# A change to a kernel

A Trainium2 kernel in raw Bass. Each change is traced through the code before it is run; then its result is given, and at the end why.

## The inputs

From the reference program:

~~~python
kernel_name = 'mk_perceiver_d1_seqx_r2_0c1513'
~~~

The reference program's inputs, by name, type and shape:

~~~text
x: float32 [16, 64, 512]
ctx_1024: float32 [16, 512, 512]
L0_xattn_Wq: float32 [512, 512]
L0_xattn_bq: float32 [512]
L0_xattn_Wk: float32 [512, 512]
L0_xattn_bk: float32 [512]
L0_xattn_Wv: float32 [512, 512]
L0_xattn_bv: float32 [512]
L0_xattn_Wo: float32 [512, 512]
L0_xattn_bo: float32 [512]
L0_attn_Wqkvg: float32 [2048, 512]
L0_attn_bqkvg: float32 [2048]
L0_attn_wave_frequency: float32 [16]
L0_attn_wave_damping: float32 [16]
L0_attn_wave_phase: float32 [16]
L0_attn_field_coupling: float32 [16, 16]
L0_attn_Wout: float32 [512, 512]
L0_attn_bout: float32 [512]
L0_ffn_W1: float32 [2048, 512]
L0_ffn_b1: float32 [2048]
L0_ffn_W2: float32 [512, 2048]
L0_ffn_b2: float32 [512]
~~~

## The kernel

This version passes the check below. Parts that the changes do not touch are left out, as marked.

~~~python
from contextlib import ExitStack
from concourse import bass, mybir
F32 = mybir.dt.float32
F32R = mybir.dt.float32r
I8 = mybir.dt.int8
ALU = mybir.AluOpType
ACT = mybir.ActivationFunctionType
AX = mybir.AxisListType
P = 128
B, T, D = 16, 64, 512
S = 512
SC = S // P
# ... lines 13 to 17 left out
NT = B * T // P
DC = D // P
FC = FF // P
# ... lines 21 to 32 left out
def perceiver_kernel(nc, x, ctx, wq, wk, wv, woT, bo, wgT, bg, freq, damp, phase, coup, woutT, bout, w1T, w2T, b2,
                     small, out):
    st = ExitStack()
    with st:
        def sb(name, shape, dt=F32):
            return st.enter_context(nc.sbuf_tensor(name, shape, dt))
        def sem(name):
# ... lines 40 to 69 left out
        lag_lo = sb("lag_lo", [P, T], F32R)
        lag_none = sb("lag_none", [P, T])
# ... lines 72 to 74 left out
        ident = sb("ident", [P, P])
        ones = sb("ones", [P, 1])
        mask8 = sb("mask8", [P, E8])
        xn = sb("xn", [P, 2, D])
# ... lines 79 to 89 left out
        ctok = sb("ctok", [P, NT])
# ... lines 91 to 98 left out
        (ctxr,), (wgraw,), (wk_lo,), (qfT, conv), (wst,) = region(
            [("ctxr", [P, 4, SC, D], F32)],
            [("wgraw", [P, 4, DC, D], F32)],
            [("wk_lo", [P, DC, D], F32R)],
            [("qfT", [P, DC, B * T], F32), ("conv", [P, NT, D], F32)],
            [("wst", [P, 4, FF], F32)])
        (ctx2,), \
            (xn6, targ, tdec, habs, cpr, wpar, wtmp, cpl, tpos), \
            (wv_hi, wv_lo, wgq_lo), (toe_hi, toe_lo, _, woutraw), (wave_hi, wave_lo) = region(
            [("ctx2", [P, 4, SC, D], F32)],
# ... lines 109 to 111 left out
            [("wv_hi", [P, DC, D], F32R), ("wv_lo", [P, DC, D], F32R), ("wgq_lo", [P, DC, D], F32R)],
            [("toe_hi", [P, H, P], F32R), ("toe_lo", [P, H, P], F32R), ("apart", [P, DC, D], F32),
             ("woutraw", [P, DC, D], F32)],
            [("wave_hi", [P, DC, B * T], F32R), ("wave_lo", [P, DC, B * T], F32R)])
        (m1_hi, m1_lo), (mt, wk_hi), (wgq_hi,), (wout_hi, wout_lo) = region(
            [("m1_hi", [P, DC, D], F32R), ("m1_lo", [P, DC, D], F32R)],
            [("mt", [P, 4, S], F32), ("wk_hi", [P, DC, D], F32R)],
            [("wgq_hi", [P, DC, D], F32R)],
            [("wout_hi", [P, DC, D], F32R), ("wout_lo", [P, DC, D], F32R)])
        (wkraw, wqraw), (qT,), (wgg_hi, wgg_lo) = region(
            [("wkraw", [P, DC, D], F32), ("wqraw", [P, DC, D], F32)],
            [("qT", [P, DC, B * T], F32)],
            [("wgg_hi", [P, DC, D], F32R), ("wgg_lo", [P, DC, D], F32R)])
        ((wvo_hi, wvo_lo, s_t, work, prob, at, amsb, amt_hi, amt_lo),
# ... lines 126 to 128 left out
         (wab, turns, sum_k, sum_q, bias_x)) = region(
            [("wvo_hi", [P, DC, D], F32R), ("wvo_lo", [P, DC, D], F32R),
             ("s_t", [P, S], F32), ("work", [P, S], F32), ("prob", [P, S], F32), ("at", [P, 2, SC, T], F32),
# ... lines 132 to 140 left out
        bank = [st.enter_context(nc.psum_tensor(f"bank{n}", [P, 512], F32)) for n in range(8)]
        small_in, bo_in, wo_in, wv_in = map(sem, ("small_in", "bo_in", "wo_in", "wv_in"))
        wst_in = [sem(f"wst_in{n}") for n in range(3)]
        wab_in = [sem(f"wab_in{n}") for n in range(3)]
        wqk_in = [sem(f"wqk_in{n}") for n in range(DC)]
        x_in = [sem(f"x_in{n}") for n in range(4)]
        ctx_in = [sem(f"ctx_in{n}") for n in range(8)]
        kvb_in, wout_in, bout_in, b2_in, stored = map(sem, ("kvb_in", "wout_in", "bout_in", "b2_in", "stored"))
        wg_in = [sem(f"wg_in{n}") for n in range(4)]
        pool_step, dve_step = sem("pool_step"), sem("dve_step")
        consts, par_in, tpos_ok = sem("consts"), sem("par_in"), sem("tpos_ok")
        ln_stats, ln_var, ln_rstd, ln_ready, xn_turned, xt_hi_ok, xt_lo_ok = map(sem, (
            "ln_stats", "ln_var", "ln_rstd", "ln_ready", "xn_turned", "xt_hi_ok", "xt_lo_ok"))
        m1_ps, m1_hi_ok, m1_lo_ok, wvo_ps, wvo_hi_ok, wvo_lo_ok = map(sem, (
            "m1_ps", "m1_hi_ok", "m1_lo_ok", "wvo_ps", "wvo_hi_ok", "wvo_lo_ok"))
        sums_ok, sumq_ok, qbias_ps, qbias_ok, u_ps, ctok_sum, ctok_ok, xbias_ps, xbias_ok, xres_ok = map(sem, (
            "sums_ok", "sumq_ok", "qbias_ps", "qbias_ok", "u_ps", "ctok_sum", "ctok_ok", "xbias_ps", "xbias_ok",
            "xres_ok"))
        abs_ok, abssum_ps, scale_ok, scaled_ok, tern_ok = map(sem, (
            "abs_ok", "abssum_ps", "scale_ok", "scaled_ok", "tern_ok"))
        q_ps, q_ok = sem("q_ps"), sem("q_ok")
# ... lines 162 to 168 stand in the diff
            "prob_turned", "at_ok", "am_ps", "am_ok", "amt_ps", "amt_hi_ok", "amt_lo_ok",
            "att_ps", "x1_ok"))
        wg_hi_ok, wg_lo_ok = ([sem(f"wg_{part}_ok{n}") for n in range(4)] for part in ("hi", "lo"))
        k_ps, v_ps, kb_ok, kact_ok, kfeat_ok, vb_ok, dep_ok, dep_hi_ok, dep_lo_ok = map(sem, (
            "k_ps", "v_ps", "kb_ok", "kact_ok", "kfeat_ok", "vb_ok", "dep_ok", "dep_hi_ok", "dep_lo_ok"))
        wq_ps, qact_ok, qf_ok, wg_ps, gate_ok, qg_ok = map(sem, (
            "wq_ps", "qact_ok", "qf_ok", "wg_ps", "gate_ok", "qg_ok"))
        conv_odd_ok = sem("conv_odd_ok")
        toe_zero, toe_in, lag_ok, conv_ps, conv_ok, conv_turned, cvt_hi_ok, cvt_lo_ok, mixed, wave_ok, \
            wave_hi_ok, wave_lo_ok = map(sem, (
                "toe_zero", "toe_in", "lag_ok", "conv_ps", "conv_ok", "conv_turned", "cvt_hi_ok", "cvt_lo_ok",
                "mixed", "wave_ok", "wave_hi_ok", "wave_lo_ok"))
        wout_hi_ok, wout_lo_ok, bout_ok, out_ps, x2_ok, b2_ok = map(sem, (
            "wout_hi_ok", "wout_lo_ok", "bout_ok", "out_ps", "x2_ok", "b2_ok"))
        w1s_ok, w2s_ok, up_ps, gelu_ok, g_hi_ok, g_lo_ok, down_used, last_down, final_ok = map(sem, (
# ... lines 184 to 190 left out
        def token(t):
            return slice(t * P, t * P + P)
# ... lines 193 to 200 left out
        def ctx_tile(b):
            return (ctxr if b % 8 < 4 else ctx2)[:, b % 4, :, :]
        def w_chunk(k):
            q = k % 4
            return rows(w1T)[:, q, :] if k < 4 else rows(w2T)[:, 4 * q:4 * q + 4, :]
        def w_place(k, at):
            return at if k < 4 else at.rearrange("p (c n) -> p c n", c=4)
# ... lines 208 to 216 stand in the diff
            return 4 + t if t < 4 else t - 2
        def first_xn(t):
# ... lines 219 to 225 stand in the diff
        @block.sync
        def _(sp):
            def first_loads(o):
                sp.dma_start(wqraw[:, o, :], rows(wq)[:, o, :]).then_inc(wqk_in[o], 16)
# ... lines 230 to 248 left out
            for b in range(B):
                if b == 4:
                    sp.wait_ge(ctok_ok, 1)
                    sp.wait_ge(mix_ok, 1)
                    sp.wait_ge(norm_ok, 1)
                if b >= 8:
                    sp.wait_ge(am_ps, b // 2 - 3)
                sp.dma_start(ctx_tile(b), rows(ctx[b])).then_inc(ctx_in[b % 8], 16)
# ... lines 257 to 264 left out
                if b == 4:
                    sp.wait_ge(lag_ok, 2)
                    sp.wait_ge(tpos_ok, 5)
                    for m, part in enumerate((lag_hi, lag_lo)):
                        sp.dma_start(lags[m, :, T:2 * T], lag_none[0:H, :]).then_inc(lag_put, 16)
                        sp.dma_start(lags[m, :, 0:T], f(part[0:H, :])).then_inc(lag_put, 16)
            for n in range(4):
                sp.wait_ge(am_ps, 5 + n // 2)
# ... lines 273 to 285 left out
            for m, part in enumerate((toe_hi, toe_lo)):
                shifted = bass.AP(tensor=lags.tensor, offset=m * H * 2 * T, ap=[[1, T], [2 * T, H], [1, T]])
                for q in range(2):
                    sp.dma_start(f(part[q * T:q * T + T, :, (1 - q) * T:(1 - q) * T + T]),
# ... lines 290 to 298 left out
        def _(pool):
            steps = [0]
            def link(ins):
                steps[0] += 1
                ins.then_inc(pool_step, 1)
                pool.wait_ge(pool_step, steps[0])
            link(pool.memset(ident[:, :], 0.0))
            pool.affine_select(out=ident[:, :], in_=ident[:, :], compare_op=ALU.not_equal, fill=1.0, base=0,
# ... lines 307 to 315 left out
            pool.iota(tpos[:, NC:CT], pattern=[[1, 1]], base=T - 1, channel_multiplier=-1,
# ... lines 317 to 331 left out
                                   ALU.mult).then_inc(ln_rstd, 1)
            for t in range(NT):
                rstd(t)
            def attn_bias(t):
# ... lines 336 to 341 stand in the diff
                rstd(NT + t)
            pool.wait_ge(k_ps, NT)
            pool.wait_ge(v_ps, NT)
            for m, buf in enumerate((toe_hi, toe_lo)):
                for q in range(2):
                    if m or q:
                        pool.wait_ge(toe_zero, 2 * m + q)
                    pool.memset(f(buf[q * T:q * T + T, :, q * T:q * T + T]), 0.0).then_inc(toe_zero, 1)
# ... lines 350 to 379 left out
        def _(act):
            def ln_apply(n, t, to):
                act.wait_ge(ln_rstd, 2 * n + 2)
                act.activation(to, resid[:, t, :], ACT.Identity, bias=ln_nb[:, n:n + 1],
                               scale=ln_rs[:, n:n + 1]).then_inc(ln_ready, 1)
            def xt_part(n, t, src):
                act.wait_ge(xn_turned, n + 1)
                act.activation(xt_hi[:, :, token(t)], src[:, :].rearrange("p (c n) -> p c n", c=DC),
                               ACT.Copy).then_inc(xt_hi_ok, 1)
# ... lines 389 to 391 left out
            act.activation(cpl[0:H, :], cpl[0:H, :], ACT.Exp, bias=nmax[0:H, :], scale=1.0,
                           accum_out=rsum[0:H, :]).then_inc(cexp_ok, 1)
            def m1_hi_part(e):
                act.wait_ge(m1_ps, e + 1)
                act.activation(m1_hi[:, e, :], bank[e][:, :], ACT.Copy).then_inc(m1_hi_ok, 1)
            def wvo_hi_part(d):
                act.wait_ge(wvo_ps, d + 1)
                act.activation(wvo_hi[:, d, :], wvo_bank(d)[:, :], ACT.Copy).then_inc(wvo_hi_ok, 1)
# ... lines 400 to 402 left out
            def first_xt(ts):
                for t in ts:
                    xt_part(t, t, turn_bank(t))
            def q_part(n):
                d, h = q_piece(n)
                act.wait_ge(q_ps, n + 1)
                act.activation(qT[:, d, half(h)], q_bank(n)[:, :], ACT.Identity, bias=qbias[:, d:d + 1],
                               scale=1.0).then_inc(q_ok, 1)
# ... lines 411 to 435 left out
            act.activation(targ[:, :, :], targ[:, :, :], ACT.Sin, bias=half_pi[:, :], scale=-1.0).then_inc(cos_ok, 1)
# ... lines 437 to 440 left out
            abs_part(6)
            q_part(6)
            q_part(7)
# ... lines 444 to 454 stand in the diff
                    act.wait_ge(exp_ok, p)
# ... lines 456 to 462 stand in the diff
                if p:
                    act.wait_ge(prob_turned, p)
                act.activation(prob[:, :], s_t[:, :], ACT.Exp, bias=nmax[:, :], scale=SCALE).then_inc(exp_ok, 1)
            def at_part(p):
                act.wait_ge(prob_turned, p + 1)
                if p:
                    act.wait_ge(am_ps, p)
                act.activation(at[:, :, :, :], bank[4][:, :].rearrange("p (c b n) -> p b c n", c=SC, b=2),
                               ACT.Copy).then_inc(at_ok, 1)
            def am_part(p):
                act.wait_ge(am_ps, p + 1)
                if p:
                    act.wait_ge(amt_ps, p)
                act.activation(amsb[:, :], bank[5][:, :], ACT.Copy).then_inc(am_ok, 1)
            def amt_hi_part(p):
                act.wait_ge(amt_ps, p + 1)
                if p:
# ... lines 480 to 544 stand in the diff
                v = wst[:, wst_slot(k), :]
                act.activation(v, v, ACT.Copy, scale=winv[:, 2 + k // 4:3 + k // 4]).then_inc(scaled_ok, 1)
            for t in range(NT):
                act.wait_ge(kb_ok, t + 1)
                if t >= 2:
# ... lines 550 to 555 stand in the diff
                scale_part(t)
                act.wait_ge(dep_ok, t + 1)
                act.activation(dep_hi[:, t, :], xn[:, t % 2, :], ACT.Copy).then_inc(dep_hi_ok, 1)
# ... lines 559 to 561 left out
            for n in range(2 * DC):
                c, tokens = piece(n)
                act.wait_ge(wq_ps, n + 1)
                act.activation(qfT[:, c, tokens], bank[4 + n % 4][:, :], ACT.Relu, bias=bqg[:, 0, c:c + 1],
# ... lines 566 to 570 left out
                act.activation(xn[:, n % 2, :], bank[4 + n % 4][:, :], ACT.Exp, bias=bqg[:, 0, c:c + 1],
                               scale=1.0).then_inc(qact_ok, 1)
            act.wait_ge(tern_ok, 8)
            for h in range(0, H, 2):
                act.wait_ge(conv_ps, h + 1)
                act.activation(dep_view(conv, h), bank[h % 4][:, 0:256].rearrange("p (n c e) -> p n c e", n=NT, c=DC),
                               ACT.Copy).then_inc(conv_ok, 1)
            def ln3(t):
                n = 2 * NT + t
                if t >= 2:
                    act.wait_ge(xn_turned, n - 1)
                ln_apply(n, t, xn[:, t % 2, :])
            for n in range(2 * DC + 1):
                if n < 2 * DC:
# ... lines 585 to 588 left out
                    act.activation(gate[:, n % 2, :], bank[6 + n % 2][:, :], ACT.Sigmoid, bias=bqg[:, 1, c:c + 1],
# ... lines 590 to 593 left out
                    act.activation(cvt_hi[:, n % 2, :], bank[n % 2][:, :], ACT.Copy).then_inc(cvt_hi_ok, 1)
                if n:
                    c, tokens = piece(n - 1)
                    act.wait_ge(wave_ok, n)
                    act.activation(wave_hi[:, c, tokens], qfT[:, c, tokens], ACT.Copy).then_inc(wave_hi_ok, 1)
                if n == 0:
                    act.wait_ge(wout_in, 16)
                    act.wait_ge(wq_ps, 2 * DC)
                    act.activation(wout_hi[:, :, :], woutraw[:, :, :], ACT.Copy).then_inc(wout_hi_ok, 1)
# ... lines 603 to 607 left out
            for t in range(6):
                xt_part(2 * NT + t, t, bank[2 + t % 2])
                if t < 5:
                    ln3(t + 2)
            for n in range(2 * FC):
# ... lines 613 to 617 left out
                act.activation(g32[:, n % 2, :], bank[n % 2][:, :], ACT.Gelu, bias=b1c[:, n % FC:n % FC + 1],
                               scale=1.0).then_inc(gelu_ok, 1)
                if n < 2:
                    xt_part(2 * NT + 6 + n, 6 + n, bank[2 + n % 2])
        @block.vector
        def _(dve):
            steps = [0]
            def link(ins):
                steps[0] += 1
                ins.then_inc(dve_step, 1)
# ... lines 628 to 638 left out
            def xt_lo_part(n, t, src):
                dve.wait_ge(xt_hi_ok, n + 1)
                dve.tensor_tensor(xt_lo[:, :, token(t)], src[:, :].rearrange("p (c n) -> p c n", c=DC),
                                  f(xt_hi[:, :, token(t)]), ALU.subtract).then_inc(xt_lo_ok, 1)
# ... lines 643 to 711 left out
            def token_part(t):
                dve.wait_ge(u_ps, 1)
                if t != 6:
                    dve.wait_ge(ctok_sum, (t + 2) % NT)
                dve.scalar_tensor_tensor(out=sum_q[:, :], in0=bank[5][:, :], scalar=1.0, in1=first_xn(t),
                                         op0=ALU.mult, op1=ALU.mult, accum_out=ctok[:, t:t + 1]).then_inc(ctok_sum, 1)
# ... lines 718 to 723 left out
            def xbias_part():
                dve.wait_ge(xbias_ps, 1)
                dve.wait_ge(bo_in, 16)
                dve.wait_ge(ctok_sum, 2)
                dve.tensor_tensor(xn[:, 1, :], bias_x[:, :], bank[7][:, :], ALU.add).then_inc(xbias_ok, 1)
            def mix_part():
# ... lines 730 to 734 left out
                dve.tensor_tensor(mix_lo[:, :], cpr[:, :], f(mix_hi[:, :]), ALU.subtract).then_inc(mix_ok, 1)
# ... lines 736 to 750 left out
            def norm_part():
# ... lines 752 to 756 left out
                dve.tensor_tensor(klag[:, :], klag[:, :], rnorm[:, :], ALU.mult).then_inc(norm_ok, 1)
# ... lines 758 to 760 left out
            dve.wait_ge(ctok_sum, NT)
            dve.tensor_scalar(ctok[:, :], ctok[:, :], qbias[:, DC:DC + 1], None, ALU.add).then_inc(ctok_ok, 1)
            dve.wait_ge(ctok_ok, 1)
            def wvo_lo_part(d):
                dve.wait_ge(wvo_hi_ok, d + 1)
                dve.tensor_tensor(wvo_lo[:, d, :], wvo_bank(d)[:, :], f(wvo_hi[:, d, :]),
                                  ALU.subtract).then_inc(wvo_lo_ok, 1)
            def scales():
                dve.wait_ge(abssum_ps, 1)
                spread = bank[5][0:H, T:2 * T]
                dve.tensor_copy(lag_hi[0:H, :], spread).then_inc(lag_ok, 1)
                dve.wait_ge(lag_ok, 1)
                dve.tensor_tensor(lag_lo[0:H, :], spread, f(lag_hi[0:H, :]), ALU.subtract).then_inc(lag_ok, 1)
                link(dve.tensor_reduce(winv[:, 0:2], bank[5][:, 0:2 * DC].rearrange("p (n k) -> p n k", n=2), AX.X,
                                       ALU.add))
                link(dve.tensor_scalar(winv[:, 0:2], winv[:, 0:2], 1.0 / (FF * D), 1e-8, ALU.mult, ALU.max))
                dve.reciprocal(winv[:, 2:4], winv[:, 0:2]).then_inc(scale_ok, 1)
# ... lines 778 to 782 left out
            def split_lo(n, lo, hi, a=0, b=DC):
                for c in range(a, b):
                    dve.wait_ge(wg_hi_ok[n], c + 1)
                    dve.tensor_tensor(lo[:, c, :], wgraw[:, w_slot(n), c, :], f(hi[:, c, :]),
                                      ALU.subtract).then_inc(wg_lo_ok[n], 1)
            def add_att(p):
                dve.wait_ge(xres_ok, p + 1)
                dve.wait_ge(att_ps, p + 1)
                dve.wait_ge(rinv_ok, p + 1)
                dve.scalar_tensor_tensor(out=resid[:, p, :], in0=bank[6][:, :], scalar=rinv[:, p:p + 1],
                                         in1=resid[:, p, :], op0=ALU.mult, op1=ALU.add).then_inc(x1_ok, 1)
            def ln2_stats(t):
                dve.wait_ge(x1_ok, t + 1)
                layer_stats(NT + t, t)
            def top8(p, k):
                src = work if k else s_t
                if k:
                    dve.wait_ge(topk, 8 * p + 2 * k)
                else:
                    dve.wait_ge(scores_ok, p + 1)
                    if p:
                        dve.wait_ge(topk, 8 * p)
                dve.max(mx8[:, k, :], src[:, :]).then_inc(topk, 1)
                dve.wait_ge(topk, 8 * p + 2 * k + 1)
                if k == 0:
                    dve.tensor_scalar(nmax[:, :], mx8[:, 0, 0:1], -SCALE, None, ALU.mult).then_inc(nmax_ok, 1)
                dve.match_replace(work[:, :], mx8[:, k, :], src[:, :], GONE).then_inc(topk, 1)
            def kept_part(p):
                dve.wait_ge(exp_ok, p + 1)
                dve.wait_ge(topk, 8 * p + 8)
                dve.scalar_tensor_tensor(out=prob[:, :], in0=work[:, :], scalar=GONE, in1=prob[:, :],
                                         op0=ALU.is_equal, op1=ALU.mult, accum_out=rsum[:, :]).then_inc(kept_ok, 1)
            def rinv_part(p):
                dve.wait_ge(kept_ok, p + 1)
                dve.reciprocal(rinv[:, p:p + 1], rsum[:, :]).then_inc(rinv_ok, 1)
# ... lines 818 to 871 stand in the diff
                dve.wait_ge(dep_hi_ok, t + 1)
                dve.tensor_tensor(dep_lo[:, t, :], xn[:, t % 2, :], f(dep_hi[:, t, :]),
                                  ALU.subtract).then_inc(dep_lo_ok, 1)
            for t in range(NT):
                feat = xn[:, t % 2, :]
                dve.wait_ge(k_ps, t + 1)
                dve.tensor_tensor(k_raw[:, t, :], bank[2 * (t % 2)][:, :], bkb[:, :], ALU.add).then_inc(kb_ok, 1)
                if t:
# ... lines 880 to 889 stand in the diff
                dve.wait_ge(kfeat_ok, t + 1)
                dve.wait_ge(vb_ok, t + 1)
                dve.tensor_tensor(feat, feat, v_raw[:, t, :], ALU.mult).then_inc(dep_ok, 1)
            deposit(NT - 1)
            ternary(NT - 1)
            def q_feature(n):
                c, tokens = piece(n)
                dve.wait_ge(qact_ok, 2 * n + 2)
                dve.scalar_tensor_tensor(out=qfT[:, c, tokens], in0=xn[:, n % 2, :], scalar=1.0, in1=qfT[:, c, tokens],
# ... lines 899 to 943 left out
            for t, turned in ((3, (0,)), (4, (1, 2)), (5, (3,)), (6, (4,)), (7, (5,))):
                add_wave(t)
                for r in turned:
                    xt_lo_part(2 * NT + r, r, bank[2 + r % 2])
            for n in range(2 * FC):
# ... lines 949 to 955 left out
                if n < 2:
                    xt_lo_part(2 * NT + 6 + n, 6 + n, bank[2 + n % 2])
# ... lines 958 to 966 left out
        def _(pe):
# ... lines 968 to 971 left out
            def turn(to, tile):
                for c in range(DC):
                    ins = pe.transpose(to[:, token(c)], tile[:, token(c)], ident[:, :])
                return ins
            def m1_step(o):
                pe.wait_ge(wqk_in[o], 32)
                for e in range(DC):
                    ins = pe.matmul(bank[e][:, :], wqraw[:, o, token(e)], wkraw[:, o, :], start=(o == 0),
                                    stop=(o == DC - 1))
                    if o == DC - 1:
                        ins.then_inc(m1_ps, 1)
            def turn_first(t):
# ... lines 984 to 986 left out
                turn(turn_bank(t), first_xn(t)).then_inc(xn_turned, 1)
# ... lines 988 to 995 left out
            for e in range(DC):
                pe.matmul(bank[4][:, e:e + 1], sum_k[:, token(e)], ones[:, :], start=True, stop=True)
            pe.matmul(bank[4][:, DC:DC + 1], bqk1[:, :].to_broadcast([P, P]), ones[:, :], start=True,
                      stop=True).then_inc(qbias_ps, 1)
            def q_product(n):
# ... lines 1001 to 1003 left out
                if n >= 4:
                    pe.wait_ge(q_ok, n - 3)
                for e in range(DC):
                    if n == 0:
                        pe.wait_ge(m1_lo_ok, e + 1)
                    ins = three(q_bank(n)[:, :], m1_hi[:, e, token(d)], m1_lo[:, e, token(d)], xt_hi[:, e, half(h)],
                                xt_lo[:, e, half(h)], e == 0, e == DC - 1)
                ins.then_inc(q_ps, 1)
# ... lines 1012 to 1022 left out
            def coupling():
                pe.wait_ge(cpr_ok, 2)
                pe.wait_ge(xt_lo_ok, 7)
                pe.matmul(bank[6][:, 0:H], cpr[0:H, :], ident[0:H, 0:H], start=True, stop=True).then_inc(coup_ps, 1)
# ... lines 1027 to 1031 left out
            def norms():
                pe.wait_ge(kern_ok, 3)
                pe.wait_ge(qbias_ok, 1)
                pe.matmul(bank[4][:, 0:P], ones[:, :].to_broadcast([P, P]), habs[:, :, :].rearrange("p h c -> p (h c)"),
# ... lines 1036 to 1042 stand in the diff
                          stop=True).then_inc(abssum_ps, 1)
            def wvo_step(d, vs):
                if vs[0] == 0:
# ... lines 1046 to 1056 stand in the diff
                if vs[-1] == DC - 1:
                    ins.then_inc(wvo_ps, 1)
            for n in range(3, 2 * DC):
                if n == 5:
                    coupling()
                if n == 6:
                    x_bias()
                if n == 7:
                    norms()
                q_product(n)
# ... lines 1067 to 1072 stand in the diff
                    if t == 0:
                        pe.wait_ge(wg_lo_ok[0], d + 1)
                    ins = three(bank[2 * (t % 2)][:, :], xt_hi[:, d, token(t)], xt_lo[:, d, token(t)], wk_hi[:, d, :],
                                wk_lo[:, d, :], d == 0, d == DC - 1)
                if ds[-1] == DC - 1:
                    ins.then_inc(k_ps, 1)
# ... lines 1079 to 1085 stand in the diff
                        pe.wait_ge(wg_lo_ok[1], d + 1)
                    ins = three(bank[2 * (t % 2) + 1][:, :], xt_hi[:, d, token(t)], xt_lo[:, d, token(t)],
# ... lines 1088 to 1143 stand in the diff
                ins.then_inc(att_ps, 1)
            def turn_prob(pair):
                pe.wait_ge(kept_ok, pair + 1)
# ... lines 1147 to 1153 stand in the diff
            def ln2_turn(t):
                pe.wait_ge(ln_ready, NT + t + 1)
# ... lines 1156 to 1226 stand in the diff
                c, tokens = piece(n)
                for d in range(DC):
                    ins = three(to, hi[:, d, token(c)], lo[:, d, token(c)], xt_hi[:, d, tokens], xt_lo[:, d, tokens],
                                d == 0, d == DC - 1)
                return ins
            for n in range(2 * DC):
                if n >= 4:
                    pe.wait_ge(qact_ok, 2 * n - 6)
                features(bank[4 + n % 4][:, :], wgq_hi, wgq_lo, n).then_inc(wq_ps, 1)
# ... lines 1236 to 1244 left out
            def wave_out(t):
# ... lines 1246 to 1252 left out
                for c in range(DC):
                    ins = three(bank[4 + t % 2][:, :], wave_hi[:, c, token(t)], wave_lo[:, c, token(t)],
                                wout_hi[:, c, :], wout_lo[:, c, :], c == 0, c == DC - 1)
                ins.then_inc(out_ps, 1)
            def turn3(t):
# ... lines 1258 to 1262 left out
                turn(bank[2 + t % 2], xn[:, t % 2, :]).then_inc(xn_turned, 1)
            pe.wait_ge(wg_lo_ok[3], DC)
            pe.wait_ge(qact_ok, 4 * DC)
            for n in range(2 * DC + 1):
                if n < 2 * DC:
# ... lines 1268 to 1270 left out
                    features(bank[6 + n % 2][:, :], wgg_hi, wgg_lo, n).then_inc(wg_ps, 1)
# ... lines 1272 to 1276 left out
                    for k in range(4):
                        ins = pe.transpose(bank[n % 2][:, token(k)], conv[:, 4 * h + k, token(c)], ident[:, :])
                    ins.then_inc(conv_turned, 1)
# ... lines 1280 to 1292 left out
            def down(n):
# ... lines 1294 to 1299 left out
                for k in range(4):
# ... lines 1301 to 1304 left out
                    pe.matmul(to, g_lo[:, n % 2, token(k)], w2s[:, n % 2, :], start=(c == 0), stop=False)
                    ins = pe.matmul(to, g_hi[:, n % 2, token(k)], w2s[:, n % 2, :], start=False, stop=(c == FC - 1))
                    if n == 2 * FC - 1:
                        ins.then_inc(last_down, 1)
                    elif k == 3:
                        ins.then_inc(down_used, 1)
            for n in range(2 * FC + 1):
                if n < 2 * FC:
# ... lines 1313 to 1316 left out
                    for d in range(DC):
                        pe.matmul(bank[n % 2][:, :], w1s[:, n % 2, d, :], xt_lo[:, d, half(n // FC)], start=(d == 0),
                                  stop=False)
                        ins = pe.matmul(bank[n % 2][:, :], w1s[:, n % 2, d, :], xt_hi[:, d, half(n // FC)],
                                        start=False, stop=(d == DC - 1))
                    ins.then_inc(up_ps, 1)
# ... lines 1323 to 1326 left out
def kernel(x, ctx_1024, L0_xattn_Wq, L0_xattn_bq, L0_xattn_Wk, L0_xattn_bk, L0_xattn_Wv, L0_xattn_bv, L0_xattn_Wo,
# ... lines 1328 to 1355 left out
    ins = {}
    for name, v in arrays.items():
        arrays[name] = v = np.ascontiguousarray(v)
        ins[name] = nc.dram_tensor(name, v.shape, mybir.dt.from_np(v.dtype), kind="ExternalInput").ap()
# ... lines 1360 to 1364 left out
~~~

## The check

Each version is built for the chip and then run in the instruction-level simulator with its race detector on. The run must end, and the outputs must be finite and agree with the reference within bounds. A version can fail by a data race, a semaphore race, a deadlock, NaN or inf, wrong values, a read of memory that it has not written, or a refusal by the build. The simulator fills memory that was never written with NaN and refuses most reads of bytes that still belong to an earlier tile.

## Change 1, to the kernel above

~~~diff
--- before.py
+++ after.py
@@ -162,7 +162,7 @@
         sp_u, lag_put, arg_ok, cos_ok, dec_ok, kern_ok, norm_ps, norm_ok = map(sem, (
             "sp_u", "lag_put", "arg_ok", "cos_ok", "dec_ok", "kern_ok", "norm_ps", "norm_ok"))
         cmax_ok, cexp_ok, cpr_ok, coup_ps, mix_ok = map(sem, ("cmax_ok", "cexp_ok", "cpr_ok", "coup_ps", "mix_ok"))
-        ctx_turned, mt_ok, scored, scores_ok = map(sem, ("ctx_turned", "mt_ok", "scored", "scores_ok"))
+        ctx_turned, mt_ok, mt1_ok, scored, scores_ok = map(sem, ("ctx_turned", "mt_ok", "mt1_ok", "scored", "scores_ok"))
         topk, nmax_ok, exp_ok, kept_ok, rinv_ok = map(sem, (
             "topk", "nmax_ok", "exp_ok", "kept_ok", "rinv_ok"))
         prob_turned, at_ok, am_ps, am_ok, amt_ps, amt_hi_ok, amt_lo_ok, att_ps, x1_ok = map(sem, (
@@ -208,9 +208,9 @@
         def w_slot(n):
             return n
         def ln2_bank(t):
-            return bank[(4, 4, 4, 4, 4, 1, 4, 5)[t]]
+            return bank[(4, 4, 4, 4, 4, 3, 4, 5)[t]]
         def ln2_xn(t):
-            return xn[:, t % 2 if t >= 5 else 0, :]
+            return xn[:, 1 if t == 7 else 0, :]
         def piece(n):
             return n % DC, half(n // DC)
         def down_bank(t):
@@ -219,7 +219,11 @@
             return xn6[:, t, :] if t < NT - 2 else xn[:, t - NT + 2, :]
         lags = nc.dram_tensor("lags", (2, H, 2 * T), F32, kind="Internal").ap()
         def wvo_bank(d):
-            return bank[6 + d % 2]
+            return bank[(4, 5, 6, 4)[d]]
+        def ctx_bank(j):
+            return bank[(0, 1, 3, 6, 0, 1, 3, 7)[j]]
+        def copied(i, j):
+            return 7 * i + max(j, 1)
         def wst_slot(k):
             return 1 + k % 3
         block = st.enter_context(nc.Block())
@@ -336,6 +340,7 @@
                 pool.wait_ge(xbias_ok, 1)
                 pool.wait_ge(ln_ready, t + 1)
                 pool.tensor_tensor(resid[:, t, :], resid[:, t, :], xn[:, 1, :], ALU.add).then_inc(xres_ok, 1)
+            pool.wait_ge(ctok_ok, 1)
             for t in range(NT):
                 attn_bias(t)
             for t in range(NT):
@@ -444,11 +449,11 @@
             def split_hi(n, hi, a, b):
                 act.wait_ge(wg_in[n], 16)
                 act.activation(hi[:, a:b, :], wgraw[:, w_slot(n), a:b, :], ACT.Copy).then_inc(wg_hi_ok[n], b - a)
-            def mt_part(g):
-                act.wait_ge(ctx_turned, g + 1)
-                if g >= 4:
-                    act.wait_ge(scored, g // 2 - 1)
-                act.activation(mt[:, g % 4, :], bank[g % 2][:, :], ACT.Copy).then_inc(mt_ok, 1)
+            def mt_part(i, j):
+                act.wait_ge(ctx_turned, 2 * DC * i + j + 1)
+                if i or j >= 4:
+                    act.wait_ge(scored, DC * i - 1 + j // 2)
+                act.activation(mt[:, j % 4, :], ctx_bank(j)[:, :], ACT.Copy).then_inc(mt_ok, 1)
             def scores_part(p):
                 act.wait_ge(scored, DC * (p + 1))
                 if p:
@@ -456,7 +461,7 @@
                     act.wait_ge(topk, 8 * p - 6)
                 else:
                     act.wait_ge(ctok_ok, 1)
-                act.activation(s_t[:, :], bank[2 + p % 2][:, :], ACT.Identity, bias=ctok[:, p:p + 1],
+                act.activation(s_t[:, :], bank[2][:, :], ACT.Identity, bias=ctok[:, p:p + 1],
                                scale=1.0).then_inc(scores_ok, 1)
             def keep_exp(p):
                 act.wait_ge(nmax_ok, p + 1)
@@ -480,65 +485,56 @@
                     act.wait_ge(att_ps, p)
                 act.activation(amt_hi[:, :], bank[7][:, :], ACT.Copy).then_inc(amt_hi_ok, 1)
             def ln2_apply(t):
-                if t:
-                    act.wait_ge(xn_turned, NT + (t if t < 6 else t - 1))
-                if t == 5:
+                if t == 7:
                     act.wait_ge(xres_ok, NT)
+                elif t:
+                    act.wait_ge(xn_turned, NT + t)
                 ln_apply(NT + t, t, ln2_xn(t))
             for i in range(NT):
-                g = 2 * DC * i
-                mt_part(g)
-                if i >= 1:
-                    scores_part(i - 1)
                 if i == 1:
-                    wvo_hi_part(1)
-                mt_part(g + 1)
-                if i == 2:
-                    wvo_hi_part(3)
-                if i >= 1:
-                    keep_exp(i - 1)
-                mt_part(g + 2)
+                    wvo_hi_part(2)
+                if i >= 2:
+                    am_part(i - 2)
+                mt_part(i, 0)
+                mt_part(i, 2)
+                mt_part(i, 3)
+                if i >= 2:
+                    amt_hi_part(i - 2)
                 if i >= 3:
-                    ln2_apply(i - 3)
-                mt_part(g + 3)
+                    xt_part(NT + i - 3, i - 3, ln2_bank(i - 3))
                 if i == 0:
                     abs_part(7)
-                if i >= 2:
-                    am_part(i - 2)
-                mt_part(g + 4)
-                if i < 2:
-                    wvo_hi_part(2 * i)
-                mt_part(g + 5)
-                if i >= 3:
-                    xt_part(NT + i - 3, i - 3, ln2_bank(i - 3))
-                if i >= 2:
-                    amt_hi_part(i - 2)
-                mt_part(g + 6)
+                    wvo_hi_part(0)
+                if i == 1:
+                    wvo_hi_part(3)
                 if i == NT - 1:
-                    split_hi(0, wk_hi, 0, DC // 2)
-                mt_part(g + 7)
-                if i == NT - 1:
-                    split_hi(0, wk_hi, DC // 2, DC)
+                    split_hi(0, wk_hi, 0, DC)
+                mt_part(i, 4)
+                mt_part(i, 5)
+                mt_part(i, 6)
+                mt_part(i, 7)
                 if i >= 1:
                     at_part(i - 1)
-            scores_part(7)
-            keep_exp(7)
-            ln2_apply(5)
+                if i >= 2:
+                    ln2_apply(i - 2)
+                scores_part(i)
+                keep_exp(i)
+                if i == 0:
+                    wvo_hi_part(1)
             am_part(6)
             xt_part(NT + 5, 5, ln2_bank(5))
+            split_hi(1, wv_hi, 0, DC // 2)
             amt_hi_part(6)
-            split_hi(1, wv_hi, 0, DC // 2)
+            split_hi(1, wv_hi, DC // 2, DC)
             at_part(7)
-            split_hi(1, wv_hi, DC // 2, DC)
-            ln2_apply(6)
+            act.wait_ge(scored, DC * NT)
+            split_hi(2, wgq_hi, 0, DC)
+            split_hi(3, wgg_hi, 0, DC)
             am_part(7)
             amt_hi_part(7)
+            ln2_apply(6)
             xt_part(NT + 6, 6, ln2_bank(6))
-            act.wait_ge(scored, DC * NT)
-            split_hi(2, wgq_hi, 0, DC)
             ln2_apply(7)
-            xt_part(NT + 7, 7, ln2_bank(7))
-            split_hi(3, wgg_hi, 0, DC)
             def scale_part(k):
                 act.wait_ge(scale_ok, 1)
                 act.wait_ge(wst_in[k % 3], 16 * (k // 3 + 1))
@@ -550,6 +546,8 @@
                     act.wait_ge(dep_lo_ok, t - 1)
                 if t < 2:
                     act.wait_ge(xn_turned, 2 * NT - 1 + t)
+                if t == 1:
+                    xt_part(NT + 7, 7, ln2_bank(7))
                 act.activation(xn[:, t % 2, :], k_raw[:, t, :], ACT.Exp).then_inc(kact_ok, 1)
                 act.wait_ge(kact_ok, 2 * t + 1)
                 act.activation(k_raw[:, t, :], k_raw[:, t, :], ACT.Relu).then_inc(kact_ok, 1)
@@ -818,54 +816,54 @@
             def amt_lo_part(p):
                 dve.wait_ge(amt_hi_ok, p + 1)
                 dve.tensor_tensor(amt_lo[:, :], bank[7][:, :], f(amt_hi[:, :]), ALU.subtract).then_inc(amt_lo_ok, 1)
+            def mt1_part(i):
+                dve.wait_ge(ctx_turned, 2 * DC * i + 2)
+                if i:
+                    dve.wait_ge(scored, DC * i - 1)
+                dve.tensor_copy(mt[:, 1, :], ctx_bank(1)[:, :]).then_inc(mt1_ok, 1)
             for i in range(NT):
-                if i >= 3:
-                    add_att(i - 3)
-                    ln2_stats(i - 3)
-                if i == 0:
-                    wvo_lo_part(0)
-                if i == 1:
-                    wvo_lo_part(1)
-                    scales()
-                if i == 2:
-                    wvo_lo_part(3)
-                if i >= 1:
-                    top8(i - 1, 0)
-                    top8(i - 1, 1)
                 if i == 1:
                     wvo_lo_part(2)
                 if i >= 1:
                     top8(i - 1, 2)
+                mt1_part(i)
+                if i == 0:
+                    wvo_lo_part(0)
+                if i >= 2:
+                    amt_lo_part(i - 2)
+                if i >= 1:
                     top8(i - 1, 3)
                     kept_part(i - 1)
                 if i >= 3:
                     xt_lo_part(NT + i - 3, i - 3, ln2_bank(i - 3))
-                if i >= 2:
-                    amt_lo_part(i - 2)
                 if i >= 1:
                     rinv_part(i - 1)
-            add_att(5)
-            ln2_stats(5)
-            split_lo(0, wk_lo, wk_hi)
-            top8(7, 0)
-            top8(7, 1)
-            xt_lo_part(NT + 5, 5, ln2_bank(5))
+                if i == 1:
+                    wvo_lo_part(3)
+                    scales()
+                if i >= 2:
+                    add_att(i - 2)
+                    ln2_stats(i - 2)
+                if i == NT - 1:
+                    split_lo(0, wk_lo, wk_hi)
+                top8(i, 0)
+                top8(i, 1)
+                if i == 0:
+                    wvo_lo_part(1)
             top8(7, 2)
             top8(7, 3)
+            kept_part(7)
             amt_lo_part(6)
-            kept_part(7)
+            xt_lo_part(NT + 5, 5, ln2_bank(5))
             rinv_part(7)
-            dve.wait_ge(am_ps, NT - 1)
-            split_lo(1, wv_lo, wv_hi, 0, DC // 2)
+            split_lo(1, wv_lo, wv_hi)
+            dve.wait_ge(am_ps, NT)
+            split_lo(2, wgq_lo, wgq_hi)
             add_att(6)
+            amt_lo_part(7)
             ln2_stats(6)
-            split_lo(1, wv_lo, wv_hi, DC // 2, DC)
-            amt_lo_part(7)
-            xt_lo_part(NT + 6, 6, ln2_bank(6))
-            dve.wait_ge(am_ps, NT)
             add_att(7)
             ln2_stats(7)
-            split_lo(2, wgq_lo, wgq_hi)
             dve.wait_ge(kvb_in, 32)
             dve.wait_ge(att_ps, NT)
             def deposit(t):
@@ -880,10 +878,12 @@
                     deposit(t - 1)
                     ternary(t - 1)
                 else:
-                    xt_lo_part(NT + 7, 7, ln2_bank(7))
+                    xt_lo_part(NT + 6, 6, ln2_bank(6))
                     split_lo(3, wgg_lo, wgg_hi)
                 dve.wait_ge(v_ps, t + 1)
                 dve.tensor_tensor(v_raw[:, t, :], bank[2 * (t % 2) + 1][:, :], bvb[:, :], ALU.add).then_inc(vb_ok, 1)
+                if t == 1:
+                    xt_lo_part(NT + 7, 7, ln2_bank(7))
                 dve.wait_ge(kact_ok, 2 * t + 2)
                 dve.scalar_tensor_tensor(out=feat, in0=feat, scalar=1.0, in1=k_raw[:, t, :], op0=ALU.min,
                                          op1=ALU.add).then_inc(kfeat_ok, 1)
@@ -1036,7 +1036,7 @@
                           start=True, stop=True).then_inc(norm_ps, 1)
             def totals():
                 pe.wait_ge(abs_ok, 2 * DC)
-                pe.wait_ge(ctok_sum, NT)
+                pe.wait_ge(wvo_lo_ok, 2)
                 pe.wait_ge(norm_ok, 1)
                 pe.transpose(bank[5][0:H, T:2 * T], klag[0:T, :], ident[0:T, 0:T])
                 pe.matmul(bank[5][:, 0:2 * DC], ones[:, :].to_broadcast([P, P]), wabs[:, :], start=True,
@@ -1046,11 +1046,13 @@
                     if d == 0:
                         pe.wait_ge(wo_in, 16)
                         pe.wait_ge(wv_in, 16)
-                        pe.wait_ge(mix_ok, 1)
+                        pe.wait_ge(norm_ok, 1)
                     elif d == 1:
-                        pe.wait_ge(xbias_ok, 1)
+                        pe.wait_ge(ctok_sum, NT)
+                    elif d == 2:
+                        pe.wait_ge(mt_ok, copied(0, 3))
                     else:
-                        pe.wait_ge(wvo_lo_ok, d - 1)
+                        pe.wait_ge(wvo_lo_ok, 1)
                 for v in vs:
                     ins = pe.matmul(wvo_bank(d)[:, :], wvraw[:, v, token(d)], woraw[:, v, :], start=(v == 0),
                                     stop=(v == DC - 1))
@@ -1067,6 +1069,8 @@
             def k_product(t, ds):
                 if ds[0] == 0:
                     pe.wait_ge(xt_lo_ok, NT + t + 1)
+                    if t == 1:
+                        pe.wait_ge(scores_ok, NT)
                     if t >= 2:
                         pe.wait_ge(kb_ok, t - 1)
                 for d in ds:
@@ -1079,7 +1083,7 @@
             def v_product(t):
                 if t >= 2:
                     pe.wait_ge(vb_ok, t - 1)
-                if t == 0:
+                if t == 1:
                     pe.wait_ge(xt_lo_ok, NT + 6)
                 for d in range(DC):
                     if t == 0:
@@ -1088,56 +1092,75 @@
                                 wv_hi[:, d, :], wv_lo[:, d, :], d == 0, d == DC - 1)
                 ins.then_inc(v_ps, 1)
             def chunk(i, j):
-                g, b, d = 2 * DC * i + j, 2 * i + j % 2, j // 2
+                b, d = 2 * i + j % 2, j // 2
                 if d == 0:
                     pe.wait_ge(ctx_in[b % 8], 16 * (b // 8 + 1))
-                if g < 2:
-                    pe.wait_ge(q_ok, g + 5)
+                if j == 3:
+                    if i == 0:
+                        pe.wait_ge(mix_ok, 1)
+                    elif i == 1:
+                        pe.wait_ge(wvo_lo_ok, 3)
+                    elif i == 2:
+                        pe.wait_ge(mt_ok, copied(1, 3))
+                    else:
+                        pe.wait_ge(x1_ok, i - 2)
+                elif j == 7:
+                    if i == 0:
+                        pe.wait_ge(xbias_ok, 1)
+                    elif i == 1:
+                        pe.wait_ge(mt_ok, copied(0, 7))
+                    else:
+                        pe.wait_ge(amt_lo_ok, i - 1)
+                elif j == 5:
+                    pe.wait_ge(mt1_ok, i + 1)
+                elif j >= 4:
+                    pe.wait_ge(mt_ok, copied(i, j - 4))
+                elif i:
+                    pe.wait_ge(mt_ok, copied(i - 1, j + 4))
                 else:
-                    pe.wait_ge(mt_ok, g - 1)
+                    pe.wait_ge(q_ok, (5, 6, 8)[j])
                 for c in range(SC):
-                    ins = pe.transpose(bank[g % 2][:, token(c)], ctx_tile(b)[:, c, token(d)], ident[:, :])
+                    ins = pe.transpose(ctx_bank(j)[:, token(c)], ctx_tile(b)[:, c, token(d)], ident[:, :])
                 ins.then_inc(ctx_turned, 1)
-            def score(s):
-                pair, d = s // DC, s % DC
-                pe.wait_ge(mt_ok, 2 * s + 2)
+            def score(pair, d):
+                pe.wait_ge(mt_ok, copied(pair, 2 * d + (d > 0)))
                 if d == 0:
-                    if pair < 2:
-                        pe.wait_ge(q_ok, 7 + pair)
+                    pe.wait_ge(mt1_ok, pair + 1)
+                    if pair:
+                        pe.wait_ge(scores_ok, pair)
                     else:
-                        pe.wait_ge(scores_ok, pair - 1)
+                        pe.wait_ge(q_ok, 2 * DC)
                 for par in range(2):
                     b = 2 * pair + par
-                    ins = pe.matmul(bank[2 + pair % 2][par * T:par * T + T, :], qT[:, d, b * T:b * T + T],
-                                    mt[:, (2 * s + par) % 4, :], start=(d == 0), stop=(d == DC - 1))
+                    ins = pe.matmul(bank[2][par * T:par * T + T, :], qT[:, d, b * T:b * T + T],
+                                    mt[:, (2 * d + par) % 4, :], start=(d == 0), stop=(d == DC - 1))
                 ins.then_inc(scored, 1)
-            def weigh(pair, cs):
-                if cs[0] == 0:
-                    pe.wait_ge(at_ok, pair + 1)
-                    if pair == 0:
-                        pe.wait_ge(lag_ok, 2)
-                        pe.wait_ge(scale_ok, 1)
-                    else:
-                        pe.wait_ge(am_ok, pair)
-                for c in cs:
+            def weigh(pair):
+                pe.wait_ge(at_ok, pair + 1)
+                if pair == 0:
+                    pe.wait_ge(lag_ok, 2)
+                    pe.wait_ge(scale_ok, 1)
+                else:
+                    pe.wait_ge(am_ok, pair)
+                for c in range(SC):
                     for par in range(2):
                         ins = pe.matmul(bank[5][par * T:par * T + T, :], at[:, par, c, :],
                                         ctx_tile(2 * pair + par)[:, c, :], start=(c == 0), stop=(c == SC - 1))
-                if cs[-1] == SC - 1:
-                    ins.then_inc(am_ps, 1)
+                ins.then_inc(am_ps, 1)
             def join(pair):
                 pe.wait_ge(am_ok, pair + 1)
-                if pair:
+                pe.wait_ge(mt_ok, copied(min(pair + 1, NT - 1), 7))
+                if pair == NT - 1:
                     pe.wait_ge(amt_lo_ok, pair)
-                else:
-                    pe.wait_ge(wvo_lo_ok, DC)
                 turn(bank[7], amsb).then_inc(amt_ps, 1)
             def project(pair):
                 pe.wait_ge(amt_lo_ok, pair + 1)
-                if pair:
+                if pair == 0:
+                    pe.wait_ge(wvo_lo_ok, DC)
+                if pair < NT - 2:
+                    pe.wait_ge(mt_ok, copied(pair + 2, 3))
+                else:
                     pe.wait_ge(x1_ok, pair)
-                else:
-                    pe.wait_ge(wvo_lo_ok, DC)
                 for d in range(DC):
                     ins = three(bank[6][:, :], amt_hi[:, token(d)], amt_lo[:, token(d)], wvo_hi[:, d, :],
                                 wvo_lo[:, d, :], d == 0, d == DC - 1)
@@ -1147,7 +1170,7 @@
                 if pair:
                     pe.wait_ge(at_ok, pair)
                 else:
-                    pe.wait_ge(norm_ok, 1)
+                    pe.wait_ge(wvo_lo_ok, DC)
                 if pair >= 2:
                     pe.wait_ge(xt_lo_ok, NT + min(pair - 1, 5))
                 turn(bank[4], prob).then_inc(prob_turned, 1)
@@ -1156,71 +1179,58 @@
                 if t < 5:
                     pe.wait_ge(at_ok, t + 2)
                 elif t == 5:
-                    pe.wait_ge(mt_ok, 2 * DC * NT)
+                    pe.wait_ge(mt_ok, copied(NT - 1, 7))
                 elif t == 6:
                     pe.wait_ge(at_ok, NT)
                 else:
                     pe.wait_ge(am_ok, NT)
                 turn(ln2_bank(t), ln2_xn(t)).then_inc(xn_turned, 1)
+            whole = tuple(range(DC))
             for i in range(NT):
-                s0 = DC * i
-                chunk(i, 0)
-                if i:
-                    score(s0 - 1)
-                if i == 1:
-                    totals()
-                chunk(i, 1)
-                if i < 2:
-                    wvo_step(2 * i, (0, 1))
-                else:
-                    weigh(i - 2, (0, 1))
-                chunk(i, 2)
-                score(s0)
-                chunk(i, 3)
-                if i < 2:
-                    wvo_step(2 * i, (2, 3))
-                else:
-                    weigh(i - 2, (2, 3))
-                chunk(i, 4)
-                score(s0 + 1)
-                chunk(i, 5)
-                if i < 2:
-                    wvo_step(2 * i + 1, (0, 1))
+                for j in range(4):
+                    chunk(i, j)
+                if i >= 2:
+                    join(i - 2)
                 if i >= 3:
                     ln2_turn(i - 3)
+                score(i, 0)
+                score(i, 1)
                 if i >= 2:
-                    join(i - 2)
-                chunk(i, 6)
-                score(s0 + 2)
-                chunk(i, 7)
-                if i < 2:
-                    wvo_step(2 * i + 1, (2, 3))
+                    project(i - 2)
+                if i == 0:
+                    wvo_step(0, whole)
+                if i == 1:
+                    wvo_step(3, whole)
+                    totals()
+                for j in range(4, 8):
+                    chunk(i, j)
                 if i >= 1:
                     turn_prob(i - 1)
-                if i >= 2:
-                    project(i - 2)
-            score(DC * NT - 1)
-            weigh(6, (0, 1, 2, 3))
+                score(i, 2)
+                score(i, 3)
+                if i >= 1:
+                    weigh(i - 1)
+                if i == 0:
+                    wvo_step(1, whole)
+                    wvo_step(2, whole)
+            ln2_turn(5)
             k_product(0, (0, 1))
             join(6)
             k_product(0, (2, 3))
-            ln2_turn(5)
-            project(6)
             turn_prob(7)
             k_product(1, (0, 1))
-            weigh(7, (0, 1, 2, 3))
+            weigh(7)
+            project(6)
+            join(7)
             k_product(1, (2, 3))
-            join(7)
+            project(7)
+            v_product(0)
             ln2_turn(6)
-            v_product(0)
-            project(7)
-            k_product(2, (0, 1, 2, 3))
             v_product(1)
             ln2_turn(7)
-            for t in range(3, NT):
-                k_product(t, (0, 1, 2, 3))
-                v_product(t - 1)
-            v_product(NT - 1)
+            for t in range(2, NT):
+                k_product(t, whole)
+                v_product(t)
             pe.wait_ge(wg_lo_ok[2], DC)
             pe.wait_ge(xt_lo_ok, 2 * NT)
             def features(to, hi, lo, n):
~~~

### Trace

1. Hunks in order:
   - New semaphore `mt1_ok`.
   - `ln2_bank(5)` goes from 1 to 3. `ln2_xn` uses slot 1 only for t=7. `wvo_bank` becomes (4,5,6,4). `ctx_bank` is new, (0,1,3,6,0,1,3,7), with `copied(i,j)=7*i+max(j,1)`.
   - Pool: a `ctok_ok` wait before `attn_bias`.
   - ACT: `mt_part(i,j)`, scores always from bank 2, loop and tail reordered, `xt_part(NT+7)` moved into the kv loop.
   - DVE: `mt1_part`, loop and tail reordered, the `am_ps, NT - 1` wait removed, `xt_lo_part` 6 and 7 moved.
   - PE: waits of `totals`, `wvo_step`, `k_product`, `v_product`, `chunk`, `score`, `join`, `project`, `turn_prob` and `ln2_turn` changed; schedule rebuilt.

2. Counting `mt_ok`. ACT copies j = 0,2,3,4,5,6,7 per trip, seven increments in that order. After j=0 the count is 7i+1, after j=2 it is 7i+2, after j=3 it is 7i+3, after j=7 it is 7i+7. `copied` gives exactly these. For j=1 DVE increments `mt1_ok` once per trip. Each semaphore has one incrementing engine, so no wait can be met by a foreign increment.

3. Slots of `mt`. `mt_part` waits `scored >= 4i-1+j//2`.
   - j=0 needs `score(i-1,2)` finished, the last reader of slot 0: 4(i-1)+3 = 4i-1, equal. j=2,3 need 4i, equal.
   - j=4,5 need 4i+1, `score(i,0)`; j=6,7 need 4i+2.
   - `mt1_part` needs 4i-1: slot 1 was last read by `score(i-1,2)`.
   - The reader waits `copied(pair, 2d+1)` for d>0, and `copied(pair,0)` plus `mt1_ok` for d=0. All slots are covered. The first `mt` writes land on `m1_hi`; `ctx_turned` follows all `q_product` matmuls, and matmuls complete in order.

4. Banks 0, 1, 3. `chunk(i,4)` waits `copied(i,0)`, `chunk(i,5)` waits `mt1_ok` i+1, `chunk(i,6)` waits `copied(i,2)`. The next trip's j=0,1,2 wait `copied(i,4..6)`. At i=0 the waits are `q_ok` 5, 6, 8; the old code guarded banks 0..3 by `q_ok` 5,6,7,8, and bank 2 is now guarded by `q_ok` 8 in `score`. Every reader is waited for.

5. Bank 6. Can a chunk destroy a wvo or projection result?
   - `chunk(0,3)` waits `mix_ok`; `wvo_step(2)` waits `copied(0,3)`=3; `chunk(1,3)` waits `wvo_lo_ok` 3; `chunk(2,3)` waits `copied(1,3)`.
   - `project(0)` waits `copied(2,3)`; `chunk(3,3)` waits `x1_ok` 1. At i=7, `chunk(7,3)` waits `x1_ok` 5, `project(5)` waits `copied(7,3)`, `project(6)` waits `x1_ok` 6.
   No overlap remains.

6. Bank 7. `chunk(0,7)` waits `xbias_ok`, `chunk(1,7)` waits `copied(0,7)`, `join(0)` at i=2 waits `copied(1,7)`, `chunk(2,7)` waits `amt_lo_ok` 1. `join(6)` waits `copied(7,7)`; `join(7)` waits `amt_lo_ok` 7. Since `amt_lo_part` waits for `amt_hi_ok`, both readers are covered.

7. Banks 4 and 5.
   - Bank 4: `wvo_step(0)` waits `norm_ok`, `wvo_step(3)` waits `wvo_lo_ok` 1, `turn_prob(0)` waits `wvo_lo_ok` 4. `ln2_turn(i-3)` waits `at_ok` i-1; `turn_prob(i-1)` waits `xt_lo_ok` NT+i-2, which is tile i-3.
   - Bank 5: `wvo_step(1)` waits `ctok_sum` NT, `totals` waits `wvo_lo_ok` 2, `weigh(0)` waits `lag_ok` and `scale_ok`.
   ACT and DVE touch each wvo bank in turn, hi then lo. The Trainium skill's PSUM page makes even two concurrent readers of one bank and quadrant an error; the hi/lo semaphore orders them.

8. Bank 2 is single-buffered now. `score(pair,0)` waits `scores_ok` pair. `k_product(1)` waits `scores_ok` NT. `v_product(1)` on bank 3 waits `xt_lo_ok` NT+6, the reader of `ln2_bank(5)`. `ln2_turn(5)` waits `copied(7,7)`, which also frees banks 0 and 1 for `k_product(0)` and `v_product(0)`.

9. Deadlock at i=0,1? ACT i=0 ends with `scores_part(0)`, `keep_exp(0)`, `wvo_hi_part(1)`. DVE runs `wvo_lo_part(0)`, `top8(0,0)`, `top8(0,1)`, `wvo_lo_part(1)`; `nmax_ok` comes before ACT needs `wvo_ps` 2. PE emits wvo 1 and 2 with `ctok_sum` and `copied(0,3)` only. At i=1 `chunk(1,3)` needs `wvo_lo_ok` 3, from DVE's first action, fed by ACT's first action. `totals` precedes chunks 4-7; `scales` follows `wvo_lo_part(3)`. The sync wait on `lag_ok` at b=4 holds at most tiles after 4, and `scales` needs tiles 0..3 only. It clears.

10. A middle trip, i=4. ACT `am_part(2)` needs `weigh(2)` from the end of i=3, whose `at_part(2)` ran in i=3. PE `join(2)`, `ln2_turn(1)`, scores, `project(2)` (`amt_lo_ok` 3, issued by DVE after `mt1_part(4)`). `turn_prob(3)` needs `kept_ok` 4 and `xt_lo_ok` NT+2. ACT `at_part(3)`, then `ln2_apply(2)` needs DVE `ln2_stats(2)`, reached after `project(2)`; then `scores_part(4)` and DVE `top8(4,0)`. No backward edge.

11. Softmax buffers. `scores_part(p)` waits `exp_ok` p and `topk` 8p-6, both readers of `s_t`. `nmax` is rewritten only after `scores_ok`, behind `exp_ok`. `work` is rewritten after `rinv_part(p-1)` waited on `kept_ok`. `s_t` is written earlier than before, at i=0: the region overlays `wab` and `sum_q`. `abs_part(7)` precedes on ACT the copy `mt_part(0, 7)`, whose `mt_ok` PE waits for in `score(0, 3)` before it raises `scored` to the 4 that `scores_part(0)` waits for, and `ctok_ok` closes `sum_q`. The exact offsets are left out.

12. `xn` slots. `ln2_apply(t)` waits `xn_turned` NT+t for t=1..6, the turn of t-1. t=7 takes slot 1 and waits `xres_ok` NT, Pool's last reader. kv t=0 waits `xn_turned` 15, t=1 waits 16, then runs `xt_part(NT+7)`. Closed.

13. Removed `am_ps, NT - 1` before `split_lo(1,...)`: `wv_lo` lies over `ctx2` tile 13. `split_lo` waits `wg_hi_ok[1]`, raised by ACT after `am_part(6)` waited `am_ps` 7. `wgq_lo` keeps `am_ps` NT; `wgq_hi` over `mt` and `wgg_hi` over `qT` follow `scored` 32. `split_hi(0)` increments by 4 at once, matching `c+1`.

14. Tail deadlock? PE: `join(6)`, `turn_prob(7)`, `weigh(7)`, `project(6)`, `join(7)`, `project(7)`, `v_product(0)`, `ln2_turn(6)`. ACT reaches `at_part(7)` before `am_part(7)`; its splits need only weight loads gated on `am_ps` 5 and 6. DVE's `am_ps` NT wait follows all that `weigh(7)` needs. `amt_hi_part(7)` needs `att_ps` 7, already issued. DVE t=0 `xt_lo_part(NT+6)` needs `ln2_turn(6)`, which depends on `wg_lo_ok[1]`, given earlier. PE `k_product(2)` needs `kb_ok` 1, free of later work.

15. Pool's `ctok_ok` wait depends on token parts and not on `xres_ok`, as far as the printed lines show. The left-out Pool and sync lines leave a small doubt.

16. Weighing: no fault found. The riskiest new access is DVE's copy into `mt[:, 1, :]` beside ACT's copies; it is closed by `dve.wait_ge(scored, DC * i - 1)` and `pe.wait_ge(mt1_ok, pair + 1)`. The forecast is a pass.

Verdict before the run: it passes the check (chance of passing: 84 in 100).

### Result

The version passed the check.

## Why change 1 passed

A near version failed with a data race:

~~~text
PsumBankConflict: PSUM bank conflict (core 0): PE WRITE(bank3) and the earlier Activation READ(bank3) both use PSUM bank 3, partitions 0-31, and nothing orders them: the earlier instruction is Activation instruction #62 and engine PE is only synchronized with Activation instructions through #61.
Prior Instruction I-650 : ACT Activation wait:S[topk]>=2 out=[dt.float32@s_t_set:[[512, 128], [1, 512]]] in=[dt.float32@bank3_set:[[512, 128], [1, 512]], dt.float32@ctok_set+1:[[8, 128], [1, 1]], 1, 0] func=ActivationFunctionType.Identity  update:S[scores_ok]++1
[cut]
~~~

From that version to this one:

~~~diff
--- before.py
+++ after.py
@@ -462,5 +462,5 @@
                 else:
                     act.wait_ge(ctok_ok, 1)
-                act.activation(s_t[:, :], bank[2 + p % 2][:, :], ACT.Identity, bias=ctok[:, p:p + 1],
+                act.activation(s_t[:, :], bank[2][:, :], ACT.Identity, bias=ctok[:, p:p + 1],
                                scale=1.0).then_inc(scores_ok, 1)
             def keep_exp(p):
~~~

The easiest place to break was bank 3. The change hands it from the second score buffer to the context transposes through `ctx_bank(2)` and `ctx_bank(6)`, while `score` writes only `bank[2]`. What keeps this right is `act.activation(s_t[:, :], bank[2][:, :], ...)`. With it, `scores_ok` covers the bank PE refills: `score(pair, 0)` waits `scores_ok` pair, and `k_product(1)` waits `scores_ok` NT. Bank 3's ordinary readers, the `mt` copies, are covered by `copied(i - 1, 6)` and `copied(i, 2)`.

The near version kept `bank[2 + p % 2]`. Its message shows an Activation Identity read of bank 3 with `S[topk]>=2`. Since 8p-6 = 2, this is `scores_part(1)`. The PE write is not named; it is likely `chunk(2, 2)`, whose wait is `copied(1, 6)` = 13. ACT passes that count before `mt_part(1, 7)`, `at_part(0)` and then `scores_part(1)`. "Only synchronized through #61" fits `weigh(0)` waiting `at_ok` 1, likely instruction #61.

By the code that read would also take transposed context instead of scores (not run to an output). The deciding rule is the message's: both use bank 3, partitions 0-31, and nothing orders them. The PSUM page agrees that a TensorE write beside a ScalarE read there is a collision.

On a chip. No chip run of this version is shown, and a pass in the simulator leaves that open.

The trace in hindsight. The forecast was right. Steps 4 and 8 decide it, with step 1's note that scores now always come from bank 2. They give bank 3 to the chunks with `q_ok` 8 first and copy counts afterwards, and bank 2 to `scores_ok`. Step 16 ranks the `mt[:, 1, :]` copy as riskiest, whereas the near run failed at the score read's bank; step 8 did not quote that line. Recounted: `copied(1, 6)` = 13, slot waits 4i-1, 4i, 4i+1, 4i+2, `x1_ok` 5 for `chunk(7, 3)`, `wv_lo` over tile 13. Step 11 leaves region offsets open and step 15 left-out Pool and sync lines; the pass settles both for the simulator only.

To carry over. When a double-buffered PSUM bank is reduced to one and the freed bank goes to another producer, check that the old consumer's index changed with the producer's. Then check that each wait before a refill covers every engine still reading that bank.
